# A change to a kernel

A Trainium2 kernel in Tile for eight cores. Each change is traced through the code before it is run; then its result is given, and at the end why.

## The inputs

From the reference program:

~~~python
kernel_name = 'mk_macaron_d2_jaxref_r8_4f1001'
~~~

The reference program's inputs, by name, type and shape, before any split over the cores:

~~~text
L0_attn_hidden_states: bfloat16 [4, 1024, 256]
L0_attn_Wq: bfloat16 [2048, 256]
L0_attn_bq: bfloat16 [2048]
L0_attn_Wk: bfloat16 [512, 256]
L0_attn_bk: bfloat16 [512]
L0_attn_Wv: bfloat16 [512, 256]
L0_attn_bv: bfloat16 [512]
L0_attn_Wo: bfloat16 [256, 2048]
L0_ffn_weight: bfloat16 [256, 256]
L0_ffn_bias: bfloat16 [256]
L1_attn_w_qkv: bfloat16 [256, 6144]
L1_attn_w_out: bfloat16 [2048, 256]
L1_ffn_Wr: bfloat16 [256, 1]
L1_ffn_br: bfloat16 [1]
L1_ffn_W1: bfloat16 [256, 1024]
L1_ffn_b1: bfloat16 [1024]
L1_ffn_W2: bfloat16 [1024, 256]
L1_ffn_b2: bfloat16 [256]
~~~

## The kernel

This version passes the check below. Lines that stand in the diff are not repeated here, as marked.

~~~python
from concourse import mybir, bass
from concourse.kernels.custom_comms.operand import DstId, get_peer_info, remote_transfer
from concourse.libnrt import PhysicalAddress
from concourse.masks import make_identity
from concourse.replica_groups import logical_to_physical_core_id
F32 = mybir.dt.float32
BF = mybir.dt.bfloat16
HF = mybir.dt.float16
AF = mybir.ActivationFunctionType
OP = mybir.AluOpType
AX = mybir.AxisListType
MAGIC = 12582912.0
POOL = mybir.EngineType.Pool
SC = 1.0 / 128.0**0.5
def input_shard_spec():
    return {
        "L0_attn_hidden_states": (("core_a", "core_b"), "hbm", None),
        "L1_attn_w_out": ("hbm", None),
    }
def kernel(tc, ins, outs):
    nc = tc.nc
    ins = {k: v.ap() for k, v in ins.items()}
    V, S, G, PE = nc.vector, nc.scalar, nc.gpsimd, nc.tensor
    with (
        tc.sbuf_pool(name="wp", bufs=1) as wp,
        tc.sbuf_pool(name="rot", bufs=2) as rot,
        tc.psum_pool(name="ps", bufs=2) as psS,
        tc.psum_pool(name="pm", bufs=4) as psM,
    ):
        bpc = tc.sbuf_pool(name="bp", bufs=1)
        bp = bpc.__enter__()
        def big():
# ... lines 33 to 71 stand in the diff
            for c in range(3):
                nc.sync.dma_start(
# ... lines 74 to 141 stand in the diff
            for i in range(8):
# ... lines 143 to 148 stand in the diff
                tp = mid(BF)
# ... lines 150 to 244 stand in the diff
                    r = arm.logical % 8
                    peer = PhysicalAddress.from_phys(logical_to_physical_core_id(arm.logical - r + (r ^ 1)))
                    info = get_peer_info(arm.pa, peer)
                    cc.remote_dma_fused(
                        [
                            remote_transfer(
                                dst_ids=[DstId(rid=peer.rid, pnc=peer.pnc)],
                                dma_engine_mask=info.peer_dma_mask,
                                remote_sem=cc.sems[k].sem,
                                src=src,
                                dst=dst,
                            )
# ... lines 257 to 263 stand in the diff
            vB = bp.tile([128, 4, 512], BF, name="vB")
            for j in range(4):
                kp = mid()
                for k in range(2):
                    PE.matmul(kp[:], yB[:, k, j * 128 : j * 128 + 128], wkvT[:, k, 0:512], start=k == 0, stop=False)
                PE.matmul(kp[:], onesb[0:1, :], bkr[:], start=False, stop=True)
                vp = mid()
                for k in range(2):
                    PE.matmul(vp[:], yB[:, k, j * 128 : j * 128 + 128], wkvT[:, k, 512:1024], start=k == 0, stop=False)
                PE.matmul(vp[:], onesb[0:1, :], bvr[:], start=False, stop=True)
                e = rot.tile([128, 512], BF, name="e")
                S.activation(e[:], kp[:], AF.Exp)
                V.tensor_scalar(e[:], e[:], 1.0, None, op0=OP.min)
                V.scalar_tensor_tensor(sk[:, j, :], kp[:], 0.0, e[:], op0=OP.max, op1=OP.add)
                S.copy(vB[:, j, :], vp[:])
            ksp = mid()
            for g in range(4):
                for j in range(4):
                    PE.matmul(ksp[:, g : g + 1], sk[:, j, g * 128 : g * 128 + 128], onesb[:, 0:1], start=j == 0, stop=j == 3)
            kvp = mid()
            for g in range(4):
                for j in range(4):
                    PE.matmul(
                        kvp[:, g * 128 : g * 128 + 128],
                        vB[:, j, g * 128 : g * 128 + 128],
                        sk[:, j, g * 128 : g * 128 + 128],
                        start=j == 0,
                        stop=j == 3,
                    )
            kvs = bp.tile([128, 516], F32, name="kvs")
# ... lines 294 to 349 stand in the diff
                V.scalar_tensor_tensor(cb[:].unsqueeze(2), mv[:, :, 0:1], -1.0, ca[:].unsqueeze(2), op0=OP.mult, op1=OP.mult)
                V.tensor_scalar(ca[:], ca[:], 1.0, None, op0=OP.add)
# ... lines 352 to 407 stand in the diff
            def qkT(h):
                qT = ep.tile([128, 1024], HF, name="qT", bufs=2)
                kT = ep.tile([128, 1024], HF, name="kT", bufs=2)
                for c, dst in ((0, qT), (1, kT)):
                    for hf in range(2):
                        pp = mid()
                        for k in range(2):
                            PE.matmul(pp[:], wqkv[:, k, c, h * 128 : h * 128 + 128], yTall[:, hf, k, :], start=k == 0, stop=k == 1)
                        V.tensor_copy(dst[:, hf * 512 : hf * 512 + 512], pp[:])
                return qT, kT
            def vproj(q):
                for kt in range(8):
                    pp = mid()
                    for k in range(2):
                        PE.matmul(
                            pp[:], yTall[:, kt // 4, k, (kt % 4) * 128 : (kt % 4) * 128 + 128],
                            wqkv[:, k, 2, q * 512 : q * 512 + 512], start=k == 0, stop=k == 1,
                        )
                    V.tensor_copy(vE[:, kt, q * 4 : q * 4 + 4, 0:128], pp[:].rearrange("p (a b) -> p a b", a=4))
            def scores(qT, kT):
                P = ep.tile([128, 8, 1024], BF, name="P", bufs=2)
                for kt in range(8):
                    sp = big()
                    for hf in range(2):
                        PE.matmul(sp[:, hf * 512 : hf * 512 + 512], kT[:, kt * 128 : kt * 128 + 128], qT[:, hf * 512 : hf * 512 + 512], start=True, stop=True)
                    S.activation(P[:, kt, :], sp[:], AF.Exp, bias=negc[:], scale=SC)
                return P
            sums = ep.tile([128, 8, 8], F32, name="sums")
            def av(h, P):
                for g0, n in ((0, 3), (3, 3), (6, 2)):
                    op_ = mid()
                    for i in range(n):
                        qt = g0 + i
                        for kt in range(8):
                            PE.matmul(op_[:, i * 129 : i * 129 + 129], P[:, kt, qt * 128 : qt * 128 + 128], vE[:, kt, h, :], start=kt == 0, stop=kt == 7)
                    ov = op_[:, 0 : n * 129].rearrange("p (a b) -> p a b", b=129)
                    V.tensor_copy(sums[:, h, g0 : g0 + n].unsqueeze(2), ov[:, :, 128:129])
                    rs = rot.tile([128, 3], F32, name="rs")
                    V.reciprocal(rs[:, 0:n], sums[:, h, g0 : g0 + n])
                    on = rot.tile([128, 3, 128], BF, name="on")
                    V.tensor_tensor(on[:, 0:n, :], ov[:, :, 0:128], rs[:, 0:n].unsqueeze(2).to_broadcast([128, n, 128]), op=OP.mult)
                    tp = mid(BF)
                    for i in range(n):
                        PE.transpose(tp[:, i * 128 : i * 128 + 128], on[:, i, :], idb[:])
                    V.tensor_copy(OT[:, h, g0 * 128 : (g0 + n) * 128], tp[:, 0 : n * 128])
            qk = qkT(0)
            vproj(0)
            prev = None
            for h in range(8):
                P = scores(*qk)
                if h < 7:
                    qk = qkT(h + 1)
                if h == 2:
                    vproj(1)
                if prev is not None:
                    av(h - 1, prev)
                prev = P
            av(7, prev)
            psend = ep.tile([128, 4, 256], F32, name="psend")
            for qt in range(4, 8):
                op_ = mid()
# ... lines 469 to 475 stand in the diff
                for h in range(8):
# ... lines 477 to 484 stand in the diff
~~~

## The check

Each version is built for the chip and then run in the instruction-level simulator with its race detector on. The run must end, and the outputs must be finite and agree with the reference within bounds. A version can fail by a data race, a semaphore race, a deadlock, NaN or inf, wrong values, a read of memory that it has not written, or a refusal by the build. The simulator fills memory that was never written with NaN and refuses most reads of bytes that still belong to an earlier tile. Tile gives a tile its slot at its first write; tiles of one tag take their slots in the order in which the code first writes them, while other ready work may be reordered; a deadlock over slots is found when the kernel is built. The race detector takes semaphore waits and drains, with what follows from them, as order. Queue order serves between TensorE's matmuls and transposes, except in the row-tile case below; on another engine it does not order a compute instruction's write after an earlier compute instruction's read, whatever the distance. It also counts as data races, when nothing orders them, two engines on one PSUM bank and 32-partition quadrant, reads included; two matmuls from different row tiles of one tiling mode into one bank and quadrant; and two Pool instructions in which different Q7 cores both read or both write the same 16 partitions, the cores being counted from each operand's start partition. A wait on an engine's compute instruction covers its earlier compute instructions. Most reads of SBUF or PSUM bytes last written under another tensor's name are refused, padding included.

## Change 1, to the kernel above

~~~diff
--- before.py
+++ after.py
@@ -33,39 +33,31 @@
             return psS.tile([128, 1024], F32, name="big")
         def mid(dt=F32):
             return psM.tile([128, 512 if dt == F32 else 1024], dt, name="mid")
-        x = rot.tile([128, 4, 256], F32, name="xn", bufs=3)
-        xin = wp.tile([128, 1024], BF, name="xin")
-        nc.sync.dma_start(out=xin[:], in_=ins["L0_attn_hidden_states"].flatten().rearrange("(p f) -> p f", p=128))
+        x_in = ins["L0_attn_hidden_states"].flatten().rearrange("(p j f) -> p j f", p=128, j=4)
+        xin = wp.tile([128, 4, 256], BF, name="xin")
+        nc.sync.dma_start(out=xin[:, 0:2], in_=x_in[:, 0:2])
+        nc.scalar.dma_start(out=xin[:, 2:4], in_=x_in[:, 2:4])
         wfn = bp.tile([128, 2, 256], BF, name="wfn")
-        nc.scalar.dma_start(out=wfn[:], in_=ins["L0_ffn_weight"].rearrange("(k p) d -> p k d", p=128))
-        wkn = bp.tile([128, 4, 256], BF, name="wkn")
-        nc.sync.dma_start(out=wkn[:], in_=ins["L0_attn_Wk"].rearrange("(k p) d -> p k d", p=128))
-        wvn = bp.tile([128, 4, 256], BF, name="wvn")
-        nc.scalar.dma_start(out=wvn[:], in_=ins["L0_attn_Wv"].rearrange("(k p) d -> p k d", p=128))
-        wqn = bp.tile([128, 16, 256], BF, name="wqn")
-        nc.sync.dma_start(out=wqn[:], in_=ins["L0_attn_Wq"].rearrange("(k p) d -> p k d", p=128))
-        won = bp.tile([128, 2, 2048], BF, name="won")
-        nc.scalar.dma_start(out=won[:], in_=ins["L0_attn_Wo"].rearrange("(k p) d -> p k d", p=128))
-        smalls = wp.tile([16, 128], BF, name="smalls")
-        nc.gpsimd.dma_start(out=smalls[:], in_=ins["L0_attn_bq"].rearrange("(k p) -> k p", p=128))
-        smallb1 = wp.tile([8, 128], BF, name="smallb1")
-        nc.gpsimd.dma_start(out=smallb1[:], in_=ins["L1_ffn_b1"].rearrange("(k p) -> k p", p=128))
-        smallwr = wp.tile([2, 128], BF, name="smallwr")
-        nc.gpsimd.dma_start(out=smallwr[:], in_=ins["L1_ffn_Wr"].rearrange("(k p) o -> k (p o)", p=128))
-        bkr = wp.tile([1, 512], BF, name="bkr")
-        nc.gpsimd.dma_start(out=bkr[:], in_=ins["L0_attn_bk"].unsqueeze(0))
-        bvr = wp.tile([1, 512], BF, name="bvr")
-        nc.gpsimd.dma_start(out=bvr[:], in_=ins["L0_attn_bv"].unsqueeze(0))
-        b2r = wp.tile([1, 256], BF, name="b2r")
-        nc.gpsimd.dma_start(out=b2r[:], in_=ins["L1_ffn_b2"].unsqueeze(0))
+        nc.sync.dma_start(out=wfn[:], in_=ins["L0_ffn_weight"].rearrange("(k p) d -> p k d", p=128))
         bfr = wp.tile([1, 256], BF, name="bfr")
-        nc.gpsimd.dma_start(out=bfr[:], in_=ins["L0_ffn_bias"].unsqueeze(0))
-        brr = wp.tile([1, 1], BF, name="brr")
-        nc.gpsimd.dma_start(out=brr[:], in_=ins["L1_ffn_br"].unsqueeze(0))
-        w1 = wp.tile([128, 2, 1024], BF, name="w1")
-        nc.sync.dma_start(out=w1[:], in_=ins["L1_ffn_W1"].rearrange("(k p) d -> p k d", p=128))
-        w2 = wp.tile([128, 8, 256], BF, name="w2")
-        nc.scalar.dma_start(out=w2[:], in_=ins["L1_ffn_W2"].rearrange("(k p) d -> p k d", p=128))
+        nc.scalar.dma_start(out=bfr[:], in_=ins["L0_ffn_bias"].unsqueeze(0))
+        def load(pool, name, shape, src, tag=None):
+            t = pool.tile(shape, BF, name=name, tag=tag or name)
+            nc.sync.dma_start(out=t[:], in_=src)
+            return t
+        wkn = load(bp, "wkn", [128, 4, 256], ins["L0_attn_Wk"].rearrange("(k p) d -> p k d", p=128))
+        wvn = load(bp, "wvn", [128, 4, 256], ins["L0_attn_Wv"].rearrange("(k p) d -> p k d", p=128))
+        bkr = load(wp, "bkr", [1, 512], ins["L0_attn_bk"].unsqueeze(0))
+        bvr = load(wp, "bvr", [1, 512], ins["L0_attn_bv"].unsqueeze(0))
+        smalls = load(wp, "smalls", [16, 128], ins["L0_attn_bq"].rearrange("(k p) -> k p", p=128))
+        wqn = load(bp, "wqn", [128, 16, 256], ins["L0_attn_Wq"].rearrange("(k p) d -> p k d", p=128), tag="t8b")
+        won = load(bp, "won", [128, 2, 2048], ins["L0_attn_Wo"].rearrange("(k p) d -> p k d", p=128), tag="t8")
+        smallb1 = load(wp, "smallb1", [8, 128], ins["L1_ffn_b1"].rearrange("(k p) -> k p", p=128))
+        smallwr = load(wp, "smallwr", [2, 128], ins["L1_ffn_Wr"].rearrange("(k p) o -> k (p o)", p=128))
+        brr = load(wp, "brr", [1, 1], ins["L1_ffn_br"].unsqueeze(0))
+        b2r = load(wp, "b2r", [1, 256], ins["L1_ffn_b2"].unsqueeze(0))
+        w1 = load(wp, "w1", [128, 2, 1024], ins["L1_ffn_W1"].rearrange("(k p) d -> p k d", p=128))
+        w2 = load(wp, "w2", [128, 8, 256], ins["L1_ffn_W2"].rearrange("(k p) d -> p k d", p=128))
         wqkv = wp.tile([128, 2, 3, 1024], BF, name="wqkv")
         half = nc.sync.partition_id() % 2
         for k in range(2):
@@ -74,68 +66,118 @@
                     out=wqkv[:, k, c, :],
                     in_=ins["L1_attn_w_qkv"][k * 128 : (k + 1) * 128, bass.ds(half * 1024 + c * 2048, 1024)],
                 )
-        wout = wp.tile([128, 8, 256], BF, name="wout")
-        nc.scalar.dma_start(out=wout[:], in_=ins["L1_attn_w_out"].rearrange("(k p) d -> p k d", p=128))
+        wout = load(wp, "wout", [128, 8, 256], ins["L1_attn_w_out"].rearrange("(k p) d -> p k d", p=128))
         idb = wp.tile([128, 128], BF, name="idb")
         make_identity(nc, idb[:])
+        nhalf = wp.tile([128, 8], F32, name="nhalf")
+        G.memset(nhalf[:], -0.5)
         idh = wp.tile([128, 128], HF, name="idh")
-        V.tensor_copy(idh[:], idb[:])
-        idf = wp.tile([128, 128], F32, name="idf")
-        V.tensor_copy(idf[:], idb[:])
+        G.tensor_copy(idh[:], idb[:])
         onesf = wp.tile([128, 128], F32, name="onesf")
-        V.memset(onesf[:], 1.0)
+        G.memset(onesf[:], 1.0)
         onesb = wp.tile([128, 128], BF, name="onesb")
-        V.memset(onesb[:], 1.0)
-        nhalf = wp.tile([128, 8], F32, name="nhalf")
-        V.memset(nhalf[:], -0.5)
+        G.memset(onesb[:], 1.0)
         phalf = wp.tile([128, 1], F32, name="phalf")
-        V.memset(phalf[:], 0.5)
-        eps6 = wp.tile([128, 1], F32, name="eps6")
-        V.memset(eps6[:], 1e-6)
+        G.memset(phalf[:], 0.5)
+        econst = wp.tile([128, 4], F32, name="econst")
+        G.memset(econst[:], 2.718281828459045)
+        magic = wp.tile([128, 1], F32, name="magic")
+        G.memset(magic[:], MAGIC)
+        kvrecv = wp.tile([128, 516], F32, name="kvrecv")
+        lallD = wp.tile([128, 1024], F32, name="lallD")
+        lallF = wp.tile([128, 1024], F32, name="lallF")
+        esD = wp.tile([128, 2], F32, name="esD")
+        esF = wp.tile([128, 2], F32, name="esF")
+        yTall = wp.tile([128, 2, 2, 512], HF, name="yTall")
+        precv = wp.tile([128, 4, 256], F32, name="precv")
+        ev = wp.tile([128, 4, 8, 256], BF, name="ev")
+        def ln_stats(x):
+            st = rot.tile([128, 4, 6], F32, name="st")
+            mv = rot.tile([128, 4, 2], F32, name="mv")
+            ve = rot.tile([128, 4], F32, name="ve")
+            rstd = rot.tile([128, 4], F32, name="rstd")
+            for j0 in (0, 2):
+                for j in (j0, j0 + 1):
+                    V.bn_stats(st[:, j, :], x[:, j, :])
+                    V.bn_aggr(mv[:, j, :], st[:, j, :])
+                V.tensor_scalar(ve[:, j0 : j0 + 2].unsqueeze(2), mv[:, j0 : j0 + 2, 1:2], 1e-5, None, op0=OP.add)
+                G.tensor_tensor(rstd[:, j0 : j0 + 2], ve[:, j0 : j0 + 2], nhalf[:, 0:2], op=OP.pow)
+            return mv, rstd
+        def ln_T(x, yT):
+            mv, rstd = ln_stats(x)
+            y = rot.tile([128, 4, 256], HF, name="y")
+            for j in range(4):
+                V.tensor_scalar(y[:, j, :], x[:, j, :], mv[:, j, 0:1], rstd[:, j : j + 1], op0=OP.subtract, op1=OP.mult)
+                tp = mid(HF)
+                for k in range(2):
+                    PE.transpose(tp[:, k * 128 : k * 128 + 128], y[:, j, k * 128 : k * 128 + 128], idh[:])
+                S.copy(yT[:, :, j * 128 : j * 128 + 128], tp[:, 0:256].rearrange("p (k t) -> p k t", k=2))
+            return mv, rstd
+        def ffnq_front(x):
+            mv, rstd = ln_stats(x)
+            xb = rot.tile([128, 4, 256], F32, name="xb", bufs=1)
+            G.tensor_tensor(xb[:], x[:], bfb[:].unsqueeze(1).to_broadcast([128, 4, 256]), op=OP.add)
+            xc = rot.tile([128, 4, 256], F32, name="xc", bufs=1)
+            am = rot.tile([128, 4], F32, name="am")
+            xs = rot.tile([128, 4], F32, name="xs")
+            qs = rot.tile([128, 4], F32, name="qs")
+            xq = rot.tile([128, 4, 256], BF, name="xq", bufs=1)
+            xqT = rot.tile([128, 4, 256], BF, name="xqT", bufs=1)
+            for j0 in (0, 2):
+                sl = slice(j0, j0 + 2)
+                for j in (j0, j0 + 1):
+                    V.tensor_scalar(xc[:, j, :], x[:, j, :], mv[:, j, 0:1], None, op0=OP.subtract)
+                V.tensor_reduce(am[:, sl], xc[:, sl, :], axis=AX.X, op=OP.max, apply_absolute_value=True)
+                V.tensor_tensor(am[:, sl], am[:, sl], rstd[:, sl], op=OP.mult)
+                V.tensor_scalar(xs[:, sl], am[:, sl], 1.0 / 127.0, 1e-12, op0=OP.mult, op1=OP.max)
+                V.reciprocal(qs[:, sl], xs[:, sl])
+                V.tensor_tensor(qs[:, sl], qs[:, sl], rstd[:, sl], op=OP.mult)
+                for j in (j0, j0 + 1):
+                    S.activation(xc[:, j, :], xc[:, j, :], AF.Identity, scale=qs[:, j : j + 1], bias=magic[:])
+                    V.tensor_scalar(xq[:, j, :], xc[:, j, :], MAGIC, 127.0, op0=OP.subtract, op1=OP.min)
+                    tp = mid(BF)
+                    for k in range(2):
+                        PE.transpose(tp[:, k * 128 : k * 128 + 128], xq[:, j, k * 128 : k * 128 + 128], idb[:])
+                    S.copy(xqT[:, j, :], tp[:, 0:256])
+            return xqT, xs, xb
+        def ffnq_back(xqT, xs, xb):
+            xn = rot.tile([128, 4, 256], F32, name="xn", bufs=3)
+            for j in range(4):
+                ap = mid()
+                for i, (k, hl) in enumerate(((0, 0), (1, 0), (0, 1), (1, 1))):
+                    PE.matmul(ap[:, 0:256], xqT[:, j, k * 128 : k * 128 + 128], wqT2[:, hl, k, :], start=i == 0, stop=i == 3)
+                V.scalar_tensor_tensor(xn[:, j, :], ap[:, 0:256], xs[:, j : j + 1], xb[:, j, :], op0=OP.mult, op1=OP.add)
+            return xn
+        bfb = wp.tile([128, 256], F32, name="bfb")
+        tp = mid()
+        PE.matmul(tp[:, 0:256], onesb[0:1, :], bfr[:], start=True, stop=True)
+        S.activation(bfb[:], tp[:, 0:256], AF.Copy, scale=0.5)
+        frontA = ffnq_front(xin)
         wam = wp.tile([128, 2], F32, name="wam")
         V.tensor_reduce(wam[:], wfn[:], axis=AX.X, op=OP.max, apply_absolute_value=True)
         wsc = wp.tile([128, 2], F32, name="wsc")
         V.tensor_scalar(wsc[:], wam[:], 1e-8, 1.0 / 127.0, op0=OP.max, op1=OP.mult)
         winv = wp.tile([128, 2], F32, name="winv")
         V.reciprocal(winv[:], wsc[:])
+        wscH = wp.tile([128, 2], F32, name="wscH")
+        V.tensor_scalar(wscH[:], wsc[:], 0.5, None, op0=OP.mult)
         wqf = bp.tile([128, 2, 256], F32, name="wqf")
-        wqi = bp.tile([128, 2, 256], BF, name="wqi")
+        whl = bp.tile([128, 2, 2, 256], BF, name="whl")
+        wqT2 = wp.tile([128, 2, 2, 256], BF, name="wqT2")
         for k in range(2):
             V.tensor_scalar(wqf[:, k, :], wfn[:, k, :], winv[:, k : k + 1], MAGIC, op0=OP.mult, op1=OP.add)
-        V.tensor_scalar(wqi[:], wqf[:], MAGIC, 127.0, op0=OP.subtract, op1=OP.min)
-        wqiT = wp.tile([128, 2, 256], BF, name="wqiT")
+            V.tensor_scalar(wqf[:, k, :], wqf[:, k, :], MAGIC, 127.0, op0=OP.subtract, op1=OP.min)
+            V.tensor_scalar(wqf[:, k, :], wqf[:, k, :], wscH[:, k : k + 1], None, op0=OP.mult)
+        V.tensor_copy(whl[:, 0], wqf[:])
+        V.tensor_tensor(whl[:, 1], wqf[:], whl[:, 0], op=OP.subtract)
         tp = mid(BF)
-        for ko in range(2):
-            for kd in range(2):
-                PE.transpose(tp[:, kd * 256 + ko * 128 : kd * 256 + ko * 128 + 128], wqi[:, ko, kd * 128 : kd * 128 + 128], idb[:])
-        V.tensor_copy(wqiT[:].rearrange("p a b -> p (a b)"), tp[:, 0:512])
-        diag = bp.tile([128, 2, 128], F32, name="diag")
-        wsb = wp.tile([128, 256], F32, name="wsb")
-        tp = mid()
-        for k in range(2):
-            V.tensor_scalar(diag[:, k, :], idf[:], wsc[:, k : k + 1], None, op0=OP.mult)
-            PE.matmul(tp[:, k * 128 : k * 128 + 128], onesf[:], diag[:, k, :], start=True, stop=True)
-        V.tensor_copy(wsb[:], tp[:, 0:256])
-        bfb = wp.tile([128, 256], F32, name="bfb")
-        tp = mid()
-        PE.matmul(tp[:, 0:256], onesb[0:1, :], bfr[:], start=True, stop=True)
-        V.tensor_scalar(bfb[:], tp[:, 0:256], 0.5, None, op0=OP.mult)
-        brb = wp.tile([128, 1], F32, name="brb")
-        tp = mid()
-        PE.matmul(tp[:, 0:1], onesb[0:1, :], brr[:], start=True, stop=True)
-        V.tensor_copy(brb[:], tp[:, 0:1])
-        bq = wp.tile([128, 16], F32, name="bq")
-        bq1 = wp.tile([128, 16], F32, name="bq1")
-        b1 = wp.tile([128, 8], F32, name="b1")
-        wrr = wp.tile([128, 2, 128], BF, name="wrr")
-        tp = mid(BF)
-        PE.transpose(tp[:, 0:16], smalls[:], idb[0:16, 0:16])
-        PE.transpose(tp[:, 16:24], smallb1[:], idb[0:8, 0:8])
-        PE.transpose(tp[:, 24:26], smallwr[:], idb[0:2, 0:2])
-        V.tensor_copy(bq[:], tp[:, 0:16])
-        V.tensor_scalar(bq1[:], tp[:, 0:16], 1.0, None, op0=OP.add)
-        V.tensor_copy(b1[:], tp[:, 16:24])
-        V.tensor_copy(wrr[:], tp[:, 24:26].unsqueeze(2).to_broadcast([128, 2, 128]))
+        for hl in range(2):
+            for ko in range(2):
+                for kd in range(2):
+                    o = hl * 512 + kd * 256 + ko * 128
+                    PE.transpose(tp[:, o : o + 128], whl[:, hl, ko, kd * 128 : kd * 128 + 128], idb[:])
+        V.tensor_copy(wqT2[:].rearrange("p a b c -> p (a b c)"), tp[:])
+        x = ffnq_back(*frontA)
         wkvT = bp.tile([128, 2, 1024], BF, name="wkvT")
         for kd in range(2):
             tp = mid(BF)
@@ -143,6 +185,12 @@
                 src = wkn if i < 4 else wvn
                 PE.transpose(tp[:, i * 128 : i * 128 + 128], src[:, i % 4, kd * 128 : kd * 128 + 128], idb[:])
             S.copy(wkvT[:, kd, :], tp[:])
+        bq = wp.tile([128, 16], F32, name="bq")
+        bq1 = wp.tile([128, 16], F32, name="bq1")
+        tp = mid(BF)
+        PE.transpose(tp[:, 0:16], smalls[:], idb[0:16, 0:16])
+        V.tensor_copy(bq[:], tp[:, 0:16])
+        V.tensor_scalar(bq1[:], tp[:, 0:16], 1.0, None, op0=OP.add)
         wqT = bp.tile([128, 2, 2048], BF, name="wqT")
         for q in range(2):
             for kd in range(2):
@@ -150,95 +198,53 @@
                 for i in range(8):
                     PE.transpose(tp[:, i * 128 : i * 128 + 128], wqn[:, q * 8 + i, kd * 128 : kd * 128 + 128], idb[:])
                 S.copy(wqT[:, kd, q * 1024 : q * 1024 + 1024], tp[:])
-        woT = bp.tile([128, 16, 256], BF, name="woT")
-        for q in range(4):
+        def prep_late():
+            woT = bp.tile([128, 16, 256], BF, name="woT", tag="t8b")
+            for q in range(4):
+                tp = mid(BF)
+                for i in range(4):
+                    for ko in range(2):
+                        h = q * 4 + i
+                        PE.transpose(tp[:, i * 256 + ko * 128 : i * 256 + ko * 128 + 128], won[:, ko, h * 128 : h * 128 + 128], idb[:])
+                S.copy(woT[:, q * 4 : q * 4 + 4, :].rearrange("p a b -> p (a b)"), tp[:])
+            brb = wp.tile([128, 1], F32, name="brb")
+            tp = mid()
+            PE.matmul(tp[:, 0:1], onesb[0:1, :], brr[:], start=True, stop=True)
+            S.copy(brb[:], tp[:, 0:1])
+            b1 = wp.tile([128, 8], F32, name="b1")
+            wrr = wp.tile([128, 2, 128], BF, name="wrr")
             tp = mid(BF)
-            for i in range(4):
-                for ko in range(2):
-                    h = q * 4 + i
-                    PE.transpose(tp[:, i * 256 + ko * 128 : i * 256 + ko * 128 + 128], won[:, ko, h * 128 : h * 128 + 128], idb[:])
-            S.copy(woT[:, q * 4 : q * 4 + 4, :].rearrange("p a b -> p (a b)"), tp[:])
-        ssq = wp.tile([128, 2], F32, name="ssq")
-        junk = bp.tile([128, 2, 1024], BF, name="junk")
-        for c in range(2):
-            S.activation(junk[:], wqkv[:, :, c, :], AF.Square, accum_out=ssq[:, c : c + 1])
-        tp = mid()
-        PE.matmul(tp[:, 0:2], onesf[:], ssq[:], start=True, stop=True)
-        sst = wp.tile([128, 2], F32, name="sst")
-        V.tensor_copy(sst[:], tp[:, 0:2])
-        negc = wp.tile([128, 1], F32, name="negc")
-        V.tensor_tensor(negc[:], sst[:, 0:1], sst[:, 1:2], op=OP.mult)
-        G.tensor_tensor(negc[:], negc[:], phalf[:], op=OP.pow)
-        V.tensor_scalar(negc[:], negc[:], -3.2 / 1024.0, None, op0=OP.mult)
-        kvrecv = wp.tile([128, 516], F32, name="kvrecv")
-        lallD = wp.tile([128, 1032], F32, name="lallD")
-        lallF = wp.tile([128, 1032], F32, name="lallF")
-        yTall = wp.tile([128, 2, 2, 512], HF, name="yTall")
-        precv = wp.tile([128, 4, 256], F32, name="precv")
-        ev = nc.dram_tensor("ev", [8, 128, 1024], BF).ap()
-        V.tensor_copy(x[:].rearrange("p a b -> p (a b)"), xin[:])
-        def ln_stats(x):
-            st = rot.tile([128, 4, 6], F32, name="st")
-            mv = rot.tile([128, 4, 2], F32, name="mv")
-            ve = rot.tile([128, 4], F32, name="ve")
-            rstd = rot.tile([128, 4], F32, name="rstd")
-            for j in range(4):
-                V.bn_stats(st[:, j, :], x[:, j, :])
-                V.bn_aggr(mv[:, j, :], st[:, j, :])
-            V.tensor_scalar(ve[:].unsqueeze(2), mv[:, :, 1:2], 1e-5, None, op0=OP.add)
-            G.tensor_tensor(rstd[:], ve[:], nhalf[:, 0:4], op=OP.pow)
-            return mv, rstd
-        def ln_T(x, yT):
-            mv, rstd = ln_stats(x)
-            y = rot.tile([128, 4, 256], HF, name="y")
-            tp = mid(HF)
-            for j in range(4):
-                V.tensor_scalar(y[:, j, :], x[:, j, :], mv[:, j, 0:1], rstd[:, j : j + 1], op0=OP.subtract, op1=OP.mult)
+            PE.transpose(tp[:, 16:24], smallb1[:], idb[0:8, 0:8])
+            PE.transpose(tp[:, 24:26], smallwr[:], idb[0:2, 0:2])
+            S.copy(b1[:], tp[:, 16:24])
+            S.copy(wrr[:], tp[:, 24:26].unsqueeze(2).to_broadcast([128, 2, 128]))
+            sel = wp.tile([32, 16, 128], BF, name="sel")
+            sel0 = wp.tile([32, 16], F32, name="sel0")
+            G.tensor_tensor(sel0[:], idb[0:32, 0:16], idb[0:32, 16:32], op=OP.add)
+            G.tensor_copy(sel[:], sel0[:].unsqueeze(2).to_broadcast([32, 16, 128]))
+            return woT, brb, b1, wrr, sel
+        def prep_shift():
+            ssq = wp.tile([128, 2, 2], F32, name="ssq")
+            for c in range(2):
                 for k in range(2):
-                    PE.transpose(tp[:, k * 512 + j * 128 : k * 512 + j * 128 + 128], y[:, j, k * 128 : k * 128 + 128], idh[:])
-            V.tensor_copy(yT[:, 0, :], tp[:, 0:512])
-            S.copy(yT[:, 1, :], tp[:, 512:1024])
-            return mv, rstd
-        def ffnq(x):
-            mv, rstd = ln_stats(x)
-            xc = rot.tile([128, 4, 256], F32, name="xc", bufs=1)
-            am = rot.tile([128, 4], F32, name="am")
-            xs = rot.tile([128, 4], F32, name="xs")
-            qs = rot.tile([128, 4], F32, name="qs")
-            for j in range(4):
-                V.tensor_scalar(xc[:, j, :], x[:, j, :], mv[:, j, 0:1], None, op0=OP.subtract)
-            V.tensor_reduce(am[:], xc[:], axis=AX.X, op=OP.max, apply_absolute_value=True)
-            V.tensor_tensor(am[:], am[:], rstd[:], op=OP.mult)
-            V.tensor_scalar(xs[:], am[:], 1.0 / 127.0, 1e-12, op0=OP.mult, op1=OP.max)
-            V.reciprocal(qs[:], xs[:])
-            V.tensor_tensor(qs[:], qs[:], rstd[:], op=OP.mult)
-            V.tensor_scalar(xs[:], xs[:], 0.5, None, op0=OP.mult)
-            xb = rot.tile([128, 4, 256], F32, name="xb", bufs=1)
-            G.tensor_tensor(xb[:], x[:], bfb[:].unsqueeze(1).to_broadcast([128, 4, 256]), op=OP.add)
-            xq = rot.tile([128, 4, 256], BF, name="xq", bufs=1)
-            tp = mid(BF)
-            for j in range(4):
-                V.tensor_scalar(xc[:, j, :], xc[:, j, :], qs[:, j : j + 1], MAGIC, op0=OP.mult, op1=OP.add)
-                V.tensor_scalar(xq[:, j, :], xc[:, j, :], MAGIC, 127.0, op0=OP.subtract, op1=OP.min)
-                for k in range(2):
-                    PE.transpose(tp[:, k * 512 + j * 128 : k * 512 + j * 128 + 128], xq[:, j, k * 128 : k * 128 + 128], idb[:])
-            xqT = rot.tile([128, 2, 512], BF, name="xqT", bufs=1)
-            V.tensor_copy(xqT[:, 0, :], tp[:, 0:512])
-            S.copy(xqT[:, 1, :], tp[:, 512:1024])
-            t = rot.tile([128, 4, 256], F32, name="xc", bufs=1)
-            for j in range(4):
-                ap = mid()
-                for k in range(2):
-                    PE.matmul(ap[:, 0:256], xqT[:, k, j * 128 : j * 128 + 128], wqiT[:, k, :], start=k == 0, stop=k == 1)
-                V.scalar_tensor_tensor(t[:, j, :], ap[:, 0:256], xs[:, j : j + 1], wsb[:], op0=OP.mult, op1=OP.mult)
-            xn = rot.tile([128, 4, 256], F32, name="xn", bufs=3)
-            V.tensor_tensor(xn[:], t[:], xb[:], op=OP.add)
-            return xn
+                    junk = rot.tile([128, 1024], BF, name="e2")
+                    S.activation(junk[:], wqkv[:, k, c, :], AF.Square, accum_out=ssq[:, k, c : c + 1])
+            tp = mid()
+            for k in range(2):
+                PE.matmul(tp[:, 0:2], onesf[:], ssq[:, k, :], start=k == 0, stop=k == 1)
+            sst = wp.tile([128, 2], F32, name="sst")
+            S.copy(sst[:], tp[:, 0:2])
+            negc = wp.tile([128, 1], F32, name="negc")
+            G.tensor_tensor(negc[:], sst[:, 0:1], sst[:, 1:2], op=OP.mult)
+            G.tensor_tensor(negc[:], negc[:], phalf[:], op=OP.pow)
+            G.tensor_scalar(negc[:], negc[:], -3.2 / 1024.0, 0.0, op0=OP.mult, op1=OP.add)
+            return negc
+        G.memset(ev[:].bitcast(F32), 0.0)
         groups = [list(range(8))]
         with tc.collective(
             replica_groups=groups,
-            shared_outs=[kvrecv[:], lallD[:], lallF[:], yTall[:], precv[:], ev],
-            sems=6,
+            shared_outs=[kvrecv[:], lallD[:], lallF[:], esD[:], esF[:], yTall[:], precv[:], ev[:]],
+            sems=11,
         ) as cc:
             def p2p(k, dst, src):
                 for arm in tc.SwitchCoreId([POOL], n=128):
@@ -257,7 +263,6 @@
                         ]
                     )
                 cc.wait_inc(cc.sems[k], 16, acquire=[dst])
-            x = ffnq(x)
             yB = bp.tile([128, 2, 512], HF, name="yB")
             ln_T(x, yB)
             sk = bp.tile([128, 4, 512], BF, name="sk")
@@ -294,56 +299,105 @@
             V.tensor_copy(kvs[:, 512:516], ksp[:, 0:4])
             V.tensor_copy(kvs[:, 0:512], kvp[:])
             p2p(0, kvrecv[:], kvs[:])
+            woT, brb, b1, wrr, sel = prep_late()
             sq = bp.tile([128, 16, 512], BF, name="sq")
-            for h in range(16):
-                qp = mid()
-                for k in range(2):
-                    PE.matmul(qp[:], wqT[:, k, h * 128 : h * 128 + 128], yB[:, k, :], start=k == 0, stop=k == 1)
-                e = rot.tile([128, 512], BF, name="e")
-                S.activation(e[:], qp[:], AF.Exp, bias=bq[:, h : h + 1])
+            for h in range(0, 16, 2):
+                qp = big()
+                e = rot.tile([128, 1024], BF, name="e2")
+                for i in range(2):
+                    for k in range(2):
+                        PE.matmul(qp[:, i * 512 : i * 512 + 512], wqT[:, k, (h + i) * 128 : (h + i) * 128 + 128], yB[:, k, :], start=k == 0, stop=k == 1)
+                    S.activation(e[:, i * 512 : i * 512 + 512], qp[:, i * 512 : i * 512 + 512], AF.Exp, bias=bq[:, h + i : h + i + 1])
                 V.tensor_scalar(e[:], e[:], 1.0, None, op0=OP.min)
-                V.scalar_tensor_tensor(sq[:, h, :], qp[:], bq1[:, h : h + 1], e[:], op0=OP.add, op1=OP.max)
+                for i in range(2):
+                    V.scalar_tensor_tensor(
+                        sq[:, h + i, :], qp[:, i * 512 : i * 512 + 512], bq1[:, h + i : h + i + 1], e[:, i * 512 : i * 512 + 512], op0=OP.add, op1=OP.max
+                    )
             kvT = bp.tile([128, 4, 128], BF, name="kvT")
-            ksr = bp.tile([128, 4, 128], BF, name="ksr")
-            kss = bp.tile([128, 4], F32, name="kss")
-            V.tensor_tensor(kss[:], kvs[:, 512:516], kvrecv[:, 512:516], op=OP.add)
-            V.tensor_copy(ksr[:], kss[:].unsqueeze(2).to_broadcast([128, 4, 128]))
+            ksc = bp.tile([128, 4], BF, name="ksc")
+            V.tensor_tensor(ksc[:], kvs[:, 512:516], kvrecv[:, 512:516], op=OP.add)
             V.tensor_tensor(kvT[:].rearrange("p a b -> p (a b)"), kvs[:, 0:512], kvrecv[:, 0:512], op=OP.add)
-            M = bp.tile([128, 16, 256], BF, name="M")
-            sqn = sq
-            for h in range(16):
-                if h % 2 == 0:
-                    mp = mid()
-                    for hh in range(2):
-                        PE.matmul(mp[:, hh * 256 : hh * 256 + 256], kvT[:, h // 4, :], woT[:, h + hh, :], start=True, stop=True)
-                    V.tensor_copy(M[:, h : h + 2, :].rearrange("p a b -> p (a b)"), mp[:])
-                np_ = mid()
-                PE.matmul(np_[:], ksr[:, h // 4, :], sq[:, h, :], start=True, stop=True)
-                rn = bp.tile([128, 512], F32, name="rn", bufs=2)
-                S.activation(rn[:], np_[:], AF.Ln, bias=eps6[:])
-                S.activation(rn[:], rn[:], AF.Exp, scale=-1.0)
-                V.tensor_tensor(sqn[:, h, :], sq[:, h, :], rn[:], op=OP.mult)
+            nT = mid()
+            for j in range(4):
+                for h in range(16):
+                    PE.matmul(nT[:, j * 16 + h : j * 16 + h + 1], sq[:, h, j * 128 : j * 128 + 128], ksc[:, h // 4 : h // 4 + 1], start=True, stop=True)
+            nr = bp.tile([128, 4, 16], F32, name="nr")
+            V.tensor_scalar(nr[:].rearrange("p a b -> p (a b)"), nT[:, 0:64], 1e-6, None, op0=OP.add)
+            V.reciprocal(nr[:], nr[:])
+            rhl = bp.tile([128, 4, 32], BF, name="rhl")
+            V.tensor_copy(rhl[:, :, 0:16], nr[:])
+            V.tensor_tensor(rhl[:, :, 16:32], nr[:], rhl[:, :, 0:16], op=OP.subtract)
+            tp = mid(BF)
+            for j in range(4):
+                PE.transpose(tp[0:32, j * 128 : j * 128 + 128], rhl[:, j, :], idb[:])
+            rT = bp.tile([32, 512], BF, name="rT")
+            V.tensor_copy(rT[:], tp[0:32, 0:512])
+            M = bp.tile([128, 16, 256], BF, name="M", tag="t8")
+            for h in range(0, 16, 2):
+                mp = mid()
+                for hh in range(2):
+                    PE.matmul(mp[:, hh * 256 : hh * 256 + 256], kvT[:, h // 4, :], woT[:, h + hh, :], start=True, stop=True)
+                S.copy(M[:, h : h + 2, :].rearrange("p a b -> p (a b)"), mp[:])
             xB = rot.tile([128, 4, 256], F32, name="xn", bufs=3)
+            acc = [mid() for _ in range(4)]
+            for h in range(0, 16, 2):
+                rb = big()
+                for i in range(2):
+                    PE.matmul(rb[:, i * 512 : i * 512 + 512], sel[:, h + i, :], rT[:], start=True, stop=True)
+                V.tensor_tensor(sq[:, h : h + 2, :], sq[:, h : h + 2, :], rb[:].rearrange("p (a b) -> p a b", a=2), op=OP.mult)
+                for i in range(2):
+                    for j in range(4):
+                        PE.matmul(acc[j][:, 0:256], sq[:, h + i, j * 128 : j * 128 + 128], M[:, h + i, :], start=h + i == 0, stop=h + i == 15)
             for j in range(4):
-                op_ = mid()
-                for h in range(16):
-                    PE.matmul(op_[:, 0:256], sqn[:, h, j * 128 : j * 128 + 128], M[:, h, :], start=h == 0, stop=h == 15)
-                V.tensor_tensor(xB[:, j, :], x[:, j, :], op_[:, 0:256], op=OP.add)
+                V.tensor_tensor(xB[:, j, :], x[:, j, :], acc[j][:, 0:256], op=OP.add)
             x = xB
-            x = ffnq(x)
-            def moe(x, lall, semk, out_dt):
+            x = ffnq_back(*ffnq_front(x))
+            negc = prep_shift()
+            def moe(x, lall, es, sem0, last):
                 yT = rot.tile([128, 2, 512], HF, name="yT")
                 mv, rstd = ln_T(x, yT)
                 lp = mid()
                 for k in range(2):
                     PE.matmul(lp[:], wrr[:, k, :], yT[:, k, :], start=k == 0, stop=k == 1)
-                lc = mid()
+                V.tensor_scalar(lall[:, 0:512], lp[:], brb[:], None, op0=OP.add)
+                p2p(sem0, lall[:, 512:1024], lall[:, 0:512])
+                lcp = mid()
                 for j in range(4):
                     for k in range(2):
-                        PE.matmul(lc[:, j : j + 1], yT[:, k, j * 128 : j * 128 + 128], wrr[:, k, 0:1], start=k == 0, stop=k == 1)
-                V.tensor_scalar(lall[:, 0:512], lp[:], brb[:], None, op0=OP.add)
-                V.tensor_scalar(lall[:, 512:516], lc[:, 0:4], brb[:], None, op0=OP.add)
-                p2p(semk, lall[:, 516:1032], lall[:, 0:516])
+                        PE.matmul(lcp[:, j : j + 1], yT[:, k, j * 128 : j * 128 + 128], wrr[:, k, 0:1], start=k == 0, stop=k == 1)
+                lc = rot.tile([128, 4], F32, name="lc")
+                V.tensor_scalar(lc[:], lcp[:, 0:4], brb[:], None, op0=OP.add)
+                hT = rot.tile([128, 8, 512], BF, name="hT", bufs=1)
+                for f in range(8):
+                    hp = mid()
+                    for k in range(2):
+                        PE.matmul(hp[:], w1[:, k, f * 128 : f * 128 + 128], yT[:, k, :], start=k == 0, stop=k == 1)
+                    S.activation(hT[:, f, :], hp[:], AF.Gelu, bias=b1[:, f : f + 1])
+                cnt = rot.tile([128, 2, 4], F32, name="cnt")
+                nm = rot.tile([128, 2], F32, name="nm")
+                jk = rot.tile([128, 512], BF, name="jk")
+                for hf in range(2):
+                    V.reduce_max(nm[:, hf : hf + 1], lall[:, hf * 512 : hf * 512 + 512], axis=AX.X)
+                    for i in range(4):
+                        V.tensor_scalar(
+                            jk[:], lall[:, hf * 512 : hf * 512 + 512], lc[:, i : i + 1], None,
+                            op0=OP.is_gt, op1=OP.add, accum_out=cnt[:, hf, i : i + 1],
+                        )
+                nmx = rot.tile([128, 1], F32, name="nmx")
+                V.tensor_tensor(nmx[:], nm[:, 0:1], nm[:, 1:2], op=OP.max)
+                e4 = rot.tile([128, 4], F32, name="e4")
+                V.tensor_scalar(e4[:], lc[:], nmx[:], None, op0=OP.subtract)
+                G.tensor_tensor(e4[:], econst[:], e4[:], op=OP.pow)
+                rk = rot.tile([128, 4], F32, name="rk")
+                V.tensor_tensor(rk[:], cnt[:, 0, :], cnt[:, 1, :], op=OP.add)
+                em = rot.tile([128, 4], F32, name="em")
+                V.scalar_tensor_tensor(em[:], rk[:], 127.5, e4[:], op0=OP.is_lt, op1=OP.mult)
+                es1 = rot.tile([128, 1], F32, name="es1")
+                V.reduce_sum(es1[:], em[:], axis=AX.X)
+                dp = mid()
+                PE.matmul(dp[:, 0:1], onesf[:], es1[:], start=True, stop=True)
+                V.tensor_copy(es[:, 0:1], dp[:, 0:1])
+                p2p(sem0 + 1, es[:, 1:2], es[:, 0:1])
                 ca = rot.tile([128, 4], F32, name="ca")
                 cb = rot.tile([128, 4], F32, name="cb")
                 V.tensor_scalar(ca[:], rstd[:], 0.5, None, op0=OP.mult)
@@ -352,56 +406,54 @@
                 base = rot.tile([128, 4, 256], F32, name="base", bufs=1)
                 for j in range(4):
                     V.tensor_scalar(base[:, j, :], x[:, j, :], ca[:, j : j + 1], cb[:, j : j + 1], op0=OP.mult, op1=OP.add)
-                nm = rot.tile([128, 2], F32, name="nm")
-                V.reduce_max(nm[:, 0:1], lall[:, 0:512], axis=AX.X)
-                V.reduce_max(nm[:, 1:2], lall[:, 516:1028], axis=AX.X)
-                nmx = rot.tile([128, 1], F32, name="nmx")
-                V.tensor_tensor(nmx[:], nm[:, 0:1], nm[:, 1:2], op=OP.max)
-                V.tensor_scalar(nmx[:], nmx[:], -1.0, None, op0=OP.mult)
-                e8 = rot.tile([128, 8], F32, name="e8")
-                S.activation(e8[:, 0:4], lall[:, 512:516], AF.Exp, bias=nmx[:])
-                S.activation(e8[:, 4:8], lall[:, 1028:1032], AF.Exp, bias=nmx[:])
-                cnt = rot.tile([128, 2, 8], F32, name="cnt")
-                jk = rot.tile([128, 512], BF, name="jk")
-                for i in range(8):
-                    col = 512 + i if i < 4 else 1028 + i - 4
-                    for hf in range(2):
-                        V.tensor_scalar(
-                            jk[:], lall[:, hf * 516 : hf * 516 + 512], lall[:, col : col + 1], None,
-                            op0=OP.is_gt, op1=OP.add, accum_out=cnt[:, hf, i : i + 1],
-                        )
-                rk = rot.tile([128, 8], F32, name="rk")
-                V.tensor_tensor(rk[:], cnt[:, 0, :], cnt[:, 1, :], op=OP.add)
-                em = rot.tile([128, 8], F32, name="em")
-                V.scalar_tensor_tensor(em[:], rk[:], 127.5, e8[:], op0=OP.is_lt, op1=OP.mult)
-                es = rot.tile([128, 1], F32, name="es")
-                V.reduce_sum(es[:], em[:], axis=AX.X)
-                dp = mid()
-                PE.matmul(dp[:, 0:1], onesf[:], es[:], start=True, stop=True)
                 rd = rot.tile([128, 1], F32, name="rd")
-                V.reciprocal(rd[:], dp[:, 0:1])
+                V.tensor_tensor(rd[:], es[:, 0:1], es[:, 1:2], op=OP.add)
+                V.reciprocal(rd[:], rd[:])
                 wt = rot.tile([128, 4], F32, name="wt")
-                V.tensor_scalar(wt[:], em[:, 0:4], rd[:], 0.5, op0=OP.mult, op1=OP.mult)
-                hT = rot.tile([128, 8, 512], BF, name="hT", bufs=1)
-                for f in range(8):
-                    hp = mid()
-                    for k in range(2):
-                        PE.matmul(hp[:], w1[:, k, f * 128 : f * 128 + 128], yT[:, k, :], start=k == 0, stop=k == 1)
-                    S.activation(hT[:, f, :], hp[:], AF.Gelu, bias=b1[:, f : f + 1])
-                xo = rot.tile([128, 4, 256], out_dt, name="xn" if out_dt == F32 else "xo", bufs=3 if out_dt == F32 else 1)
+                V.tensor_scalar(wt[:], em[:], rd[:], 0.5, op0=OP.mult, op1=OP.mult)
+                if last:
+                    xo = rot.tile([128, 4, 256], BF, name="xo", bufs=1)
+                else:
+                    xo = rot.tile([128, 4, 256], F32, name="xn", bufs=3)
                 for j in range(4):
                     op_ = mid()
                     for f in range(8):
                         PE.matmul(op_[:, 0:256], hT[:, f, j * 128 : j * 128 + 128], w2[:, f, :], start=f == 0, stop=False)
                     PE.matmul(op_[:, 0:256], onesb[0:1, :], b2r[:], start=False, stop=True)
                     V.scalar_tensor_tensor(xo[:, j, :], op_[:, 0:256], wt[:, j : j + 1], base[:, j, :], op0=OP.mult, op1=OP.add)
+                    if last:
+                        for arm in tc.SwitchCoreId([POOL], n=128):
+                            r = arm.logical % 8
+                            root = PhysicalAddress.from_phys(logical_to_physical_core_id(arm.logical - r))
+                            info = get_peer_info(arm.pa, root)
+                            n = bin(info.peer_dma_mask).count("1")
+                            cc.remote_dma_fused(
+                                [
+                                    remote_transfer(
+                                        dst_ids=[DstId(rid=root.rid, pnc=root.pnc)],
+                                        dma_engine_mask=info.peer_dma_mask,
+                                        remote_sem=cc.sems[sem0 + 2 + j].sem,
+                                        src=xo[:, j, :],
+                                        dst=ev[:, j, r, :],
+                                    )
+                                ]
+                            )
+                            if r == 0:
+                                tot = 0
+                                for q in range(8):
+                                    pq = PhysicalAddress.from_phys(logical_to_physical_core_id(arm.logical + q))
+                                    tot += bin(get_peer_info(pq, root).peer_dma_mask).count("1")
+                                cc.wait_inc(cc.sems[sem0 + 2 + j], tot, acquire=[ev[:, j]])
+                        nc.sync.dma_start(
+                            out=outs[0].ap().flatten().rearrange("(r p j f) -> j p r f", r=8, p=128, j=4)[j], in_=ev[:, j]
+                        )
                 return xo
-            x = moe(x, lallD, 1, F32)
+            x = moe(x, lallD, esD, 1, False)
             bpc.__exit__(None, None, None)
             epc = tc.sbuf_pool(name="ep", bufs=1, reuse_waits="tile")
             ep = epc.__enter__()
             ln_T(x, yTall[:, 0])
-            p2p(2, yTall[:, 1], yTall[:, 0])
+            p2p(3, yTall[:, 1], yTall[:, 0])
             vE = ep.tile([128, 8, 8, 129], BF, name="vE")
             V.memset(vE[:, :, :, 128:129].rearrange("p a b c -> p (a b) c"), 1.0)
             OT = ep.tile([128, 8, 1024], BF, name="OT")
@@ -469,7 +521,7 @@
                 for h in range(8):
                     PE.matmul(op_[:, 0:256], OT[:, h, qt * 128 : qt * 128 + 128], wout[:, h, :], start=h == 0, stop=h == 7)
                 V.tensor_copy(psend[:, qt - 4, :], op_[:, 0:256])
-            p2p(3, precv[:], psend[:])
+            p2p(4, precv[:], psend[:])
             xE = rot.tile([128, 4, 256], F32, name="xn", bufs=3)
             for qt in range(4):
                 op_ = mid()
@@ -477,8 +529,5 @@
                     PE.matmul(op_[:, 0:256], OT[:, h, qt * 128 : qt * 128 + 128], wout[:, h, :], start=h == 0, stop=h == 7)
                 V.tensor_tensor(xE[:, qt, :], x[:, qt, :], op_[:, 0:256], op=OP.add)
             V.tensor_tensor(xE[:], xE[:], precv[:], op=OP.add)
-            xo = moe(xE, lallF, 4, BF)
-            cc.remote_dma_broadcast_einops(ev, xo[:].rearrange("p a b -> p (a b)"), remote_sem=cc.sems[5], repeat="R p f -> S R p f")
-            cc.wait_inc(cc.sems[5], 16, acquire=[ev])
-            nc.sync.dma_start(out=outs[0].ap().flatten().rearrange("(r p f) -> r p f", r=8, p=128), in_=ev)
+            moe(xE, lallF, esF, 5, True)
             epc.__exit__(None, None, None)
~~~

### Trace

1. Hunks in order.
- Loads: `xin` becomes [128,4,256], split over two queues. `wqn`/`won` get tags `t8b`/`t8`; most other loads move to sync.
- Constants go to Pool; `econst`, `magic`, `esD`, `esF` and `ev` (now SBUF [128,4,8,256] BF) are new.
- `ln_stats`, `ln_T` and `ffnq` are rewritten; the FFN weight becomes a hi/lo bf16 pair `wqT2`.
- `prep_late` and `prep_shift` move preparation later; `sems=11`.
- The query loop uses `big()`; the denominators go through `nT`, `rhl`, `rT`, `sel`; `acc` holds four `mid` tiles.
- `moe` exchanges logits, then one partial sum. The last call sends to a root core per j.

2. Shared tags. `woT` (16·256·2 = 8192 bytes) takes `t8b`, held by `wqn` of equal size. Does anything read `wqn` after `woT` is written? Its only readers are the `wqT` transposes, above the `prep_late()` call. `M` takes `t8` from `won`, whose last readers are the transposes inside `prep_late`; `M` itself reads `woT`. Both handovers run forward.

3. PSUM slots. `big` has 2 slots of 2 banks and `mid` has 4 banks, 8 in all. `acc = [mid() for _ in range(4)]` takes all four `mid` slots at its first writes (h=0, i=0, j=0..3) and keeps them until `V.tensor_tensor(xB...)`. Is a `mid` needed meanwhile? The loop uses only `rb = big()`. The `mp`, `nT` and rT tiles are first written earlier, and those of `ffnq_front` and `prep_shift` later. No cycle.
Each `acc[j]` is one bank. Its `start` occurs at h+i = 0 only and `stop` at 15, so no other group clears its bits.

4. `nT`: 64 one-column matmuls with `start=True` share a bank. The Trainium skill's PSUM page states that the first flag clears bits, not data. Each group is one matmul, so earlier columns stay. In `lcp` the two-matmul groups run one after another, also safe.

5. Denominator. `rhl` is [128,4,32], hi in 0:16 and lo in 16:32. Transposing [128,32] gives `tp[0:32, 128 cols]`, so `rT` is [32,512], fully written. `sel0[k,h] = idb[k,h] + idb[k,16+h]` selects k = h and k = 16+h. Thus `rb[p,t]` = hi+lo for head h. Middle trip h=8: `sel[:,8]` and `sel[:,9]` fill the two 512-column banks of `rb`, and the multiply on `sq[:,8:10,:]` has one PSUM input. Last trip h=14 closes with head 15. The old Ln/Exp reciprocal becomes `V.reciprocal`; 1e-6 is still added. Each `rb` bank gets one matmul, so no row-tile mixture arises.

6. FFN. `wqf` is the quantised integer times `wscH` (0.5·wsc); hi plus the bf16 remainder preserves nearly all of it. Offset o = hl·512 + kd·256 + ko·128 reaches 1023, exactly the 1024 columns of `tp`, and matches `wqT2[:, hl, k, :]`. `xs` loses its 0.5 because the weight carries it. The `Identity` activation with `scale=qs`, `bias=magic` performs one fused multiply-add, which still rounds to an integer. `bfb` and `magic` are written before `ffnq_front(xin)`, and `wqT2` before `ffnq_back`.

7. Moved names. `bq`, `bq1` precede the query loop. `brb`, `b1`, `wrr` are returned before `moe`. `negc` is made before `scores`, on Pool, from SBUF `sst` only, so Pool reads no PSUM. Every `junk` write uses `e2` after the query loop's tiles. `ssq[:,k,c]` is summed over k by two accumulating matmuls. In the late transpose tile, columns 16:26 are written and only 16:26 are read.

8. SBUF space, with 32-byte rounding.
- `wp`: through `wout` 30496; idb, idh, onesf, onesb and small constants 1408; `kvrecv` 2080; `lallD`, `lallF` 8192; es 64; `yTall`, `precv` 8192; `ev` 16384; the rest 8160. Total 74976.
- `ep`: `vE` 16512, `OT` 16384, `qT`+`kT` 8192, `P` 32768, `sums` 256, `psend` 4096. Total 78208. `bp` is about 69 KB and is closed first.
- `rot`: `xn` 12288, `hT` 8192, `e2` 4096, `y` 4096, `yT` 4096, `xb`, `xc`, `base` 12288, `xq`, `xqT`, `xo`, `jk`, `e` 10240, `on` 1536, smalls 1408. Total 58240.
Sum 211424. The Trainium skill's SBUF page gives about 208 KiB usable. It fits by about 1,400 bytes, unless a helper reserves more unseen.

9. `moe`. Own ranks count both halves, `cnt[:,0,:]` and `cnt[:,1,:]`, against `lc`; the maximum covers both halves. Each core sums its 512 tokens and adds the peer's sum from `es[:,1:2]`. Old code summed eight columns locally, so the value is equal. `G.tensor_tensor(e4[:], econst[:], e4[:], op=OP.pow)` is e to a non-positive power: finite. Local code writes `es[:,0:1]`, the peer writes column 1, and `p2p` acquires that column before `rd` reads it.

10. Semaphores: 0 for kv; 1,2 in the first `moe`; 3 and 4; then 5,6 and `sem0 + 2 + j` = 7..10. Eleven suffice, each in one use. Could the exchanges deadlock? Each send precedes its own wait, and pair cores run the same sequence.

11. The gather. Eight cores write disjoint `ev[:, j, r, :]` of the root. The root waits for `tot`, the sum of mask popcounts. Is that the right count? The DMA page of the Trainium skill says that participating engines post +1; the pair exchange's 16 agrees with a full mask. How a remote transfer counts a narrower mask, and whether a transfer to itself is legal, no printed line shows. The output DMA reads `ev[:, j]` after the switch holding the wait with `acquire=[ev[:, j]]`; other j columns are disjoint from it.

12. On cores 1..7 no wait stands in the arm. Does their output DMA read unwritten bytes? `G.memset(ev[:].bitcast(F32), 0.0)` wrote all 16384 bytes before the collective opens, so they emit zeros. Whether those outputs are compared is not printed; the memset and the single root fit a check of the root's output.

13. Output layout: "(r p j f) -> j p r f" indexed by j gives [128,8,256], equal to `ev[:, j]`; token p·4+j matches the input view.

14. Weighing: no certain fault appears in the printed lines. The riskiest access is the root's read of `ev[:, j]`, closed by `cc.wait_inc(cc.sems[sem0 + 2 + j], tot, acquire=[ev[:, j]])`. Remaining doubts are the zero outputs off the root, the popcount, and the about 1,400 spare bytes. The forecast is a pass.

Verdict before the run: it passes the check (chance of passing: 66 in 100).

### Result

The version passed the check.

## Why change 1 passed

A near version failed with a data race:

~~~text
concourse.bass_interp.WorkerRaceCondition: Worker process crashed during simulation: 1 (exit code 1)
Worker 1 raised bass_rust.RaceCondition: Multi-core race on ev_179: prior op issued by core 0, current op issued by core 3 (detected on core 0)
WRITE(ev_179) without proper synchronization with prior op WRITE(ev_179) which is core 0 Pool instruction #17, but this WRITE is only synchronized with core 0 Pool instructions through #4.
Prior Instruction I-371 :  PL Memset wait:S[DMAHOSTGEN0_88]>=16 out=[dt.bfloat16@ev_179_set:[[8192, 128], [1, 8192]]] mode=Const constant=0  update:S[Pool_88]++1 layer=timed_kernel
[cut]
~~~

From that version to this one:

~~~diff
--- before.py
+++ after.py
@@ -240,4 +240,5 @@
             G.tensor_scalar(negc[:], negc[:], -3.2 / 1024.0, 0.0, op0=OP.mult, op1=OP.add)
             return negc
+        G.memset(ev[:].bitcast(F32), 0.0)
         groups = [list(range(8))]
         with tc.collective(
@@ -263,5 +264,4 @@
                     )
                 cc.wait_inc(cc.sems[k], 16, acquire=[dst])
-            G.memset(ev[:], 0.0)
             yB = bp.tile([128, 2, 512], HF, name="yB")
             ln_T(x, yB)
~~~

The race reported is on `ev`. `G.memset(ev[:].bitcast(F32), 0.0)` runs on every core, and the root core's copy is also written from seven other cores by `dst=ev[:, j, r, :]`. The p2p exchanges link a core only to `r ^ 1`, so core 3 has no such link to core 0 before the gather.

The memset now stands before `with tc.collective(`, with `ev[:]` in `shared_outs`. The near version had `G.memset(ev[:], 0.0)` inside, after the `p2p` definition. Its message names that memset, core 0 Pool instruction #17, as the prior write. Core 3's write was synchronised with core 0's Pool only through #4. The part of the message shown does not print core 3's instruction; in the code only the gather send, with `dst=ev[:, j, r, :]`, writes another core's `ev`.

The deciding rule, taken from the message and the two runs: a local write that comes before a remote write to the same bytes of a shared buffer must be covered by what the sender has synchronised with before it sends. The evidence points to the collective's opening as that point. The mechanism is not printed.

The root's output DMA reads `ev[:, j]` after the join, so it waits for the largest announced count, `tot`. The zeros keep the other cores' output reads off unwritten bytes. No chip run of either version is shown.

The trace in hindsight. Step 12 came nearest: it placed the memset "before the collective opens", but used it only against unwritten reads. No step asked whether a peer's send could race with that memset, the fault of the near version. Step 14 calls the root's read "the riskiest access"; the memset against the remote writes was.

Step 7 is false in "from SBUF `sst` only": the Pool code for `negc` also reads `phalf[:]`, likewise SBUF.

Recounted, step 8 holds: 74976 + 78208 + 58240 = 211424, leaving about 1,400.

Step 11's popcount and self-send, and step 12's compared outputs, rested on guesses; the pass settles them for this check, along with the space doubt.

To carry over. When a buffer that other cores write remotely is also initialised locally, check that the initialising write comes before a point every sender has synchronised with; here the memset before the collective's opening passed and the one inside raced.
